# A change to a kernel

A Trainium2 kernel in raw Bass. Each change is traced through the code before it is run; then its result is given, and at the end why.

## The inputs

From the reference program:

~~~python
kernel_name = 'mk_decoder_postln_d2_seqx_r8_7ba2c5'
~~~

The reference program's inputs, by name, type and shape:

~~~text
x: float32 [4, 256, 128]
ctx_512: float32 [4, 1601, 64]
L0_attn_Wq: float32 [128, 128]
L0_attn_bq: float32 [128]
L0_attn_Wk: float32 [128, 128]
L0_attn_bk: float32 [128]
L0_attn_Wv: float32 [128, 128]
L0_attn_bv: float32 [128]
L0_attn_Wo: float32 [128, 128]
L0_attn_bo: float32 [128]
L0_xattn_Wk: float32 [128, 128]
L0_xattn_bk: float32 [128]
L0_xattn_Wq: float32 [128, 128]
L0_xattn_bq: float32 [128]
L0_xattn_Wv: float32 [128, 128]
L0_xattn_bv: float32 [128]
L0_xattn_Wck: float32 [64, 128]
L0_xattn_bck: float32 [128]
L0_xattn_Wcq: float32 [128, 128]
L0_xattn_bcq: float32 [128]
L0_xattn_Wcv: float32 [64, 128]
L0_xattn_bcv: float32 [128]
L0_xattn_Wp: float32 [128, 128]
L0_xattn_bp: float32 [128]
L0_ffn_Wg: float32 [8, 128]
L0_ffn_W1: float32 [8, 256, 128]
L0_ffn_b1: float32 [8, 256]
L0_ffn_W2: float32 [8, 256, 128]
L0_ffn_b2: float32 [8, 256]
L0_ffn_W3: float32 [8, 128, 256]
L0_ffn_b3: float32 [8, 128]
L1_attn_w_in: float32 [128, 256]
L1_attn_b_in: float32 [256]
L1_attn_w_gx: float32 [8, 32, 16]
L1_attn_b_gx: float32 [128]
L1_attn_w_ga: float32 [8, 32, 16]
L1_attn_b_ga: float32 [128]
L1_attn_a_real_param: float32 [128]
L1_attn_a_imag_param: float32 [128]
L1_attn_w_out: float32 [256, 128]
L1_attn_b_out: float32 [128]
L1_xattn_Wq: float32 [128, 128]
L1_xattn_bq: float32 [128]
L1_xattn_Wk: float32 [64, 128]
L1_xattn_bk: float32 [128]
L1_xattn_Wv: float32 [64, 128]
L1_xattn_bv: float32 [128]
L1_ffn_w1_w: float32 [512, 128]
L1_ffn_w1_s: float32 [512]
L1_ffn_w2_w: float32 [512, 128]
L1_ffn_w2_s: float32 [512]
L1_ffn_h1_w: float32 [512, 512]
L1_ffn_h1_s: float32 [512]
L1_ffn_h2_w: float32 [512, 512]
L1_ffn_h2_s: float32 [512]
L1_ffn_w3_w: float32 [128, 512]
L1_ffn_w3_s: float32 [128]
~~~

## The kernel

This version passes the check below. Parts that the changes do not touch are left out, as marked.

~~~python
from contextlib import ExitStack
import numpy as np
import concourse.bass as bass
from concourse import mybir
ALU = mybir.AluOpType
ACT = mybir.ActivationFunctionType
AX = mybir.AxisListType
F32 = mybir.dt.float32
BF16 = mybir.dt.bfloat16
F32R = mybir.dt.float32r
U32 = mybir.dt.uint32
NB, TQ, C = 4, 256, 128
T = NB * TQ
H, HD = 16, 8
TK, CC = 1601, 64
NKT = (TK + 127) // 128
KLAST = TK - 128 * (NKT - 1)
NG = H // 4
NU = NB * NG
NST = NKT + 2
ROWS = 6 * HD
KROWS = ROWS + 2
GROUP = 64
VW = HD + 1
E, DFF = 8, 256
HID = 512
CH = 512
NCH = T // CH
# ... lines 29 to 32 left out
SLOTS = 4
# ... lines 34 to 37 left out
EXP_LN = "natural_log_exp_and_others"
# ... lines 39 to 42 left out
    at, views = 0, []
# ... lines 44 to 57 left out
def decoder_program(nc, a, out):
    persistent = ExitStack()
    with persistent:
# ... lines 61 to 65 left out
        def sems(stack, *names):
            made = [sem_owner[0].enter_context(nc.semaphore(n)) for n in names]
            if sem_owner[0] is first_sems:
                first_named.extend(made)
            return made
        X = keep("X", [C, T])
        R = keep("R", [C, T])
        base = keep("base", [128, a["base"].shape[1]])
        mean_out, averager, ident, biases = columns_of(base, [C, C, 128, len(BIAS_COLUMNS)])
        ctx_t = keep("ctx_t", [128, NB, TK])
        col = {n: biases[:, i:i + 1] for i, n in enumerate(BIAS_COLUMNS)}
        kc_scr = nc.dram_tensor("kc_scr", [3, NB, 128, TK], BF16).ap()
        xs_scr = {n: nc.dram_tensor(f"{n}_scr", [NB, 6, 128, TQ], BF16).ap() for n in ("ks", "qs", "qc")}
        exp_scr = nc.dram_tensor("exp_scr", [E, 2, 128, 3 * DFF], F32).ap()
        comb_scr = nc.dram_tensor("comb_scr", [E, T], F32).ap()
        def ln_parts(stack, tag, psum_c, psum_v, r_ready, apart=False, buffers=None):
            sq, lnv, rstd = buffers or [stack.enter_context(nc.sbuf_tensor(f"{tag}_{n}", [C, T], F32)) for n in ("sq", "ln", "rstd")]
# ... lines 83 to 115 left out
        def slot(name, shape, dt):
            return slots_scope.enter_context(nc.sbuf_tensor(name, shape, dt))
        kc = [slot(f"kc{s}", [128, 2, TK], BF16) for s in range(SLOTS)]
        ks = [slot(f"ks{s}", [128, 2, TQ], BF16) for s in range(SLOTS)]
        qq = [slot(f"qq{s}", [128, 2, 2, TQ], BF16) for s in range(SLOTS)]
        masks_b = slot("masks_b", [128, 3, 2, 128], BF16)
# ... lines 122 to 124 left out
        def held(scope, name, shape, dt=F32):
            return scope.enter_context(nc.sbuf_tensor(name, shape, dt))
# ... lines 127 to 135 left out
        with ExitStack() as first_scope:
            att_w = held(first_scope, "att_w", [128, a["att_w"].shape[1]])
            qt, kt, qsq, ksq = (held(first_scope, n, [C, T]) for n in ("qt", "kt", "qsq", "ksq"))
            ksum = held(first_scope, "ksum", [128, 8])
            v0 = held(first_scope, "v0", [128, 8, C + 1])
            e1 = held(first_scope, "e1", [128, 2, 2 * TQ])
            p0 = held(first_scope, "p0", [128, NB, 2 * TQ])
            rden = held(first_scope, "rden", [128, 8])
            masks_f = held(first_scope, "masks_f", [128, 3, 2, 128])
            ln1_buffers = [held(first_scope, f"ln1_{n}", [C, T]) for n in ("ln", "rstd")]
        o_all = held(outputs_scope, "o_all", [128, NU, 2 * TQ])
        with ExitStack() as st:
            prob = held(st, "prob", [128, P_RING, 4, TQ])
            with ExitStack() as parts_scope:
                proj_w = held(parts_scope, "proj_w", [128, a["proj_w"].shape[1]])
                hi, mid, low = (held(parts_scope, n, [C, 2, TK], BF16) for n in ("hi", "mid", "low"))
# ... lines 152 to 155 left out
            vst = held(st, "vst", [128, NB, NG, NKT, 4 * VW])
            vss = held(st, "vss", [128, NB, NG, 2, 4 * VW])
# ... lines 158 to 160 left out
            ps = st.enter_context(nc.psum_tensor("ps1", [128, 8, 512], F32))
            s1 = ps[:, 4:8, :].rearrange("p (n e) k -> p n e k", e=2)
            s2 = ps[:, 0:S2_RING, :]
            o_ps = ps[:, S2_RING, :]
            wq0, wk0, wv0, wo0, bv0, half_neg, neg_col = columns_of(att_w, [C] * 6 + [1])
# ... lines 166 to 183 stand in the diff
            X_KINDS = ("qc", "qs", "ks")
            x_out = {n: sems(st, *[f"{n}_out{b}" for b in range(NB)]) for n in X_KINDS}
            SLOT_INC, SELF_INC, MAX_INC = 16 * 8, 16 * 4, 16 * 4
            (den_in, den_done, s1_ready, s1_read, pm_done, nm_ready, m1_done, mrow_ready, s2_ready, exp_done, av_done,
             o_zero, o_copied) = sems(st, "den_in", "den_done", "s1_ready", "s1_read", "pm_done", "nm_ready",
# ... lines 189 to 195 stand in the diff
            for gi, (kind, n) in enumerate(groups):
# ... lines 197 to 204 stand in the diff
                if kind == "kc":
                    return [buf[:, n % 2, c0:c0 + w] for buf in (hi, mid, low)]
                if kind == "ks":
                    return [xk[:, part, c0:c0 + w] for part in range(3)]
                return [xq[:, part, ("qc", "qs").index(kind), c0:c0 + w] for part in (1, 2, 0)]
# ... lines 210 to 220 stand in the diff
                else:
                    engine.wait_ge(v_act, n - DVE_VALUES + 1)
            by_chunk = ps[:, 4:8, :].rearrange("p (c k) n -> p c k n", k=2)
            pe_ln, pe_ln2, act_ln, act_ln2, dve_ln, x_ready = ln_parts(st, "ln1", by_chunk[:, :, 0], by_chunk[:, :, 1], g_r,
                                                                       buffers=(qsq, *ln1_buffers))
            s1_order = []
            for m in range(NU):
# ... lines 228 to 242 left out
            def head_rows(e, rows=ROWS):
                return slice(GROUP * e, GROUP * e + rows)
# ... lines 245 to 257 stand in the diff
                            at, row = GROUP * e, 32 * g + 16 * e
                            for part, r0, copies in ((0, 0, 3), (1, 3, 2), (2, 5, 1)):
                                src = kc_scr[part, b, row:row + 16, :].rearrange("(c j) t -> c (j t)", j=2)
                                sp.dma_start(kc[s][at + HD * r0:at + HD * (r0 + copies)],
                                             src.unsqueeze(0).to_broadcast([copies, HD, 2 * TK])).then_inc(slot_in[s], 16)
                    def split_out(kind, b):
                        j = last_piece[groups.index((kind, b // 2))]
                        sp.wait_ge(j_hi, j + 1)
                        sp.wait_ge(j_mid, j + 1)
                        sp.wait_ge(*lows(j))
                        q = slice(b * TQ, (b + 1) * TQ)
# ... lines 269 to 276 left out
                    def load_split(kind, m):
                        s, b, g = m % SLOTS, m // NG, m % NG
                        if g == 0:
                            sp.wait_ge(x_out[kind][b], 16 * 3)
                        for e in range(2):
                            at, row = GROUP * e, 32 * g + 16 * e
                            dst = ks[s][at:at + ROWS] if kind == "ks" else qq[s][at:at + ROWS, ("qc", "qs").index(kind)]
                            src = xs_scr[kind][b, :, row:row + 16, :].rearrange("r (c j) t -> r c (j t)", j=2)
                            sp.dma_start(dst, src).then_inc(slot_in[s] if kind == "qc" else self_in[s], 16)
                    def max_rows(m):
                        s = m % SLOTS
                        sp.wait_ge(mrow_ready, m + 1)
                        for e in range(2):
                            for part in range(2):
# ... lines 291 to 327 stand in the diff
                            if m:
                                sp.wait_ge(av_done, NST * m)
                            load_context(n)
                            for kind in X_KINDS:
                                load_split(kind, n)
                    sp.wait_ge(o_copied, NU - 1)
                    sp.dma_start(den[:, 0, :], o_all[HD:128:32, 0:NU - 1, :]).then_inc(den_in, 16)
                    sp.wait_ge(den_done, 5)
                    for part in range(3):
                        sp.dma_start(rden_rows[4 * part:4 * part + 4, 0:NU - 1, :], den_part[:, part, :]).then_inc(rden_in, 16)
# ... lines 338 to 364 stand in the diff
                            pool.wait_ge(parts_left[r], 32 * (e // 2))
                        pool.dma_start(raw[r][:], a["wexp"][e, :, 0:3 * DFF]).then_inc(raw_in, 16)
# ... lines 367 to 371 left out
                        for part, src in enumerate((raw_high[r], raw_low[r])):
                            pool.dma_start(exp_scr[e, part], src[:].bitcast(F32)).then_inc(parts_left[r], 16)
# ... lines 374 to 377 left out
                def _(pe):
                    def keys(j):
                        gi, c0, w = pieces[j]
                        kind, n = groups[gi]
                        if j >= 2:
                            pe.wait_ge(j_rem, j - 1)
                        if kind == "kc":
                            pe.wait_ge(ld_ctx[n], 16)
                            pe.matmul(ps[:, j % 2, 0:w], wck, ctx_t[:, n, c0:c0 + w], start=True, stop=True).then_inc(j_ps, 1)
                        else:
                            pe.wait_ge(x_ready, n + 1)
                            pe.matmul(ps[:, j % 2, 0:w], wx[kind], X[:, c0:c0 + w], start=True, stop=True).then_inc(j_ps, 1)
                    def values(n):
# ... lines 391 to 396 left out
                        for i in range(count):
                            if t0 is None:
                                last = pe.matmul(ps[:, 2 + n % 2, i * w:(i + 1) * w],
                                                 X[:, (2 * b + i) * 128:(2 * b + i + 1) * 128], wv_x, start=True, stop=True)
# ... lines 401 to 403 left out
                                last = pe.matmul(ps[0:k, 2 + n % 2, i * w:(i + 1) * w],
                                                 ctx_t[:, b, t * 128:t * 128 + k], wcv, start=True, stop=True)
# ... lines 406 to 411 stand in the diff
                                      start=True, stop=False)
                            last = pe.matmul(o, half_neg, qsq[:, q], start=False, stop=True)
# ... lines 414 to 419 stand in the diff
                                                 p0[:, b, t * TQ + i * 128:t * TQ + (i + 1) * 128], v0[:, 2 * b + t, :],
                                                 start=(t == 0), stop=(t == 1))
                        last.then_inc(g_o, 1)
                    def turn(c):
                        pe.wait_ge(g_otok, 2 * c + 2)
                        for i in range(4):
                            last = pe.transpose(ps[:, 4 + 2 * c, i * 128:(i + 1) * 128], o_tok[:, 4 * c + i, :], ident)
                        last.then_inc(g_t, 1)
                    def project(c):
# ... lines 429 to 493 stand in the diff
                            done = pe.matmul(o, ident_b[rows, half, :], mask[rows, half, :].unsqueeze(1).to_broadcast([64, 2, 128]),
                                             start=False, stop=(half == 1), skip_group_check=True)
                        return done
                    def score_part(m, i, e):
# ... lines 498 to 500 left out
                        if i < 12:
                            jt, c = i // 3, i % 3
                            j, t = jt // 2, jt % 2
                            return pe.matmul(bank, qq[s][rows, 0, j, t * 128:(t + 1) * 128], kc[s][rows, j, c * 512:(c + 1) * 512],
# ... lines 505 to 549 left out
                    def outputs(n, t):
# ... lines 551 to 570 left out
                    def scores_and_half(g, h):
# ... lines 572 to 587 left out
                        if h == NU * HALVES:
                            turn_maxima(NU - 1)
# ... lines 590 to 624 stand in the diff
                        act.wait_ge(j_ps, j + 1)
                        wait_parts_left(act, j)
                        if kind == "kc":
                            act.activation(parts_of(j)[0], ps[:, j % 2, 0:w], ACT.Copy).then_inc(j_hi, 1)
                        else:
                            act.activation(parts_of(j)[0], ps[:, j % 2, 0:w], ACT.Identity,
                                           bias=col[x_bias[kind]]).then_inc(j_hi, 1)
                    def middle(j):
                        act.wait_ge(j_rem, j + 1)
                        act.activation(parts_of(j)[1], rem[:, j % 2, 0:pieces[j][2]], ACT.Copy).then_inc(j_mid, 1)
                    def values(n):
                        act.wait_ge(v_ps, n + 1)
                        b, t0, count = values_order[n]
                        k = 128 if t0 + count < NKT else KLAST
# ... lines 639 to 644 stand in the diff
                                           ACT.Exp, bias=ksum[:, 2 * b + t:2 * b + t + 1], scale=2.0).then_inc(g_e1, 1)
                        act.wait_ge(g_e1, 2 * (b + 1))
                        act.activation(p0[:, b, :], e1[:, b % 2, :], ACT.Exp).then_inc(g_p, 1)
# ... lines 648 to 688 stand in the diff
                    for g in range(NU * NST):
                        n, t = g // NST, g % NST
# ... lines 691 to 693 left out
                        for e in range(2):
                            k = 2 * g + e
                            if e == 0 and g >= P_RING:
                                act.wait_ge(av_done, g - P_RING + 1)
                            act.wait_ge(s2_ready, k + 1)
# ... lines 699 to 716 stand in the diff
                        dve.wait_ge(j_hi, j + 1)
                        if j >= 2:
                            dve.wait_ge(j_mid, j - 1)
                            dve.wait_ge(*lows(j - 2))
                        high = parts_of(j)[0]
                        if kind == "kc":
                            dve.tensor_tensor(rem[:, j % 2, 0:w], ps[:, j % 2, 0:w], high, ALU.subtract).then_inc(j_rem, 1)
                        else:
                            dve.scalar_tensor_tensor(out=rem[:, j % 2, 0:w], in0=ps[:, j % 2, 0:w], scalar=col[x_bias[kind]],
                                                     in1=high, op0=ALU.add, op1=ALU.subtract).then_inc(j_rem, 1)
                    def low_part(j):
                        dve.wait_ge(j_mid, j + 1)
                        dve.tensor_tensor(parts_of(j)[2], rem[:, j % 2, 0:pieces[j][2]], parts_of(j)[1],
                                          ALU.subtract).then_inc(x_low, 1)
                    def values(n):
                        dve.wait_ge(v_ps, n + 1)
                        if values_order[n][0] == "x":
                            b = values_order[n][1]
                            dve.tensor_tensor(vss[:, b], ps[:, 2 + n % 2, 0:2 * H * VW].rearrange(
                                "p (t g n) -> p g t n", t=2, g=NG), bv_x.rearrange("p (g n) -> p g n", g=NG).unsqueeze(
                                    2).to_broadcast([128, NG, 2, 4 * VW]), ALU.add).then_inc(v_sb, 1)
                            return
                        b, t0, count = values_order[n]
                        k = 128 if t0 + count < NKT else KLAST
                        dve.tensor_copy(vst[0:k, b, :, t0:t0 + count, :], ps[0:k, 2 + n % 2, 0:count * H * VW].rearrange(
                            "p (t g n) -> p g t n", t=count, g=NG)).then_inc(v_sb, 1)
                    def divide(b):
                        o = ps[:, 4 + b, 0:2 * (C + 1)].rearrange("p (i n) -> p i n", i=2)
                        dve.wait_ge(g_o, b + 1)
                        dve.reciprocal(rden[:, 2 * b:2 * b + 2].unsqueeze(2), o[:, :, C:C + 1]).then_inc(g_rden, 1)
                        dve.wait_ge(g_rden, b + 1)
                        dve.tensor_tensor(o_tok[:, 2 * b:2 * b + 2, :], o[:, :, 0:C],
                                          rden[:, 2 * b:2 * b + 2].unsqueeze(2).to_broadcast([128, 2, C]),
                                          ALU.mult).then_inc(g_otok, 1)
                    def residual(c):
                        dve.wait_ge(g_wo, c + 1)
# ... lines 753 to 795 stand in the diff
                        banks = s1[:, n % 2, :, :]
                        if i < 12:
                            jt, c = i // 3, i % 3
                            dve.tensor_reduce(pm[:, m % 2, c, :, jt], banks, AX.X, ALU.max).then_inc(s1_read, 1)
                        elif i == 12:
                            dve.tensor_reduce(pm[:, m % 2, 3, :, :], banks[:, :, 0:4 * KLAST].rearrange("p e (i n) -> p e i n", i=4),
                                              AX.X, ALU.max).then_inc(s1_read, 1)
# ... lines 803 to 819 left out
                    for m in range(NU):
                        for i in range(HALVES):
# ... lines 822 to 829 stand in the diff
                            dve.memset(o_ps, 0.0).then_inc(o_zero, 1)
                    row(NU - 1)
                    dve.wait_ge(den_in, 16)
                    reciprocals(dve, den, den_part, den_done)
        def right(name, shape, dt=F32):
            return persistent.enter_context(nc.sbuf_tensor(name, shape, dt, side="right"))
        up_w = [[right(f"up_{part}{s}", [128, 2 * DFF], F32R) for part in ("high", "low")] for s in range(2)]
        down_w = [[right(f"down_{part}{s}", [128, DFF], F32R) for part in ("high", "low")] for s in range(2)]
        exp_bias = [right(f"exp_bias{s}", [128, 2 * (DFF // 128)]) for s in range(2)]
        up_in, down_in = ([persistent.enter_context(nc.semaphore(f"{n}_in{s}")) for s in range(2)] for n in ("up", "down"))
# ... lines 840 to 842 left out
def emit_rest(nc, a, out, keep, sems, first_sems, first_named, ln_parts, X, R, ctx_t, col, o_all, scopes, later, rden_rows, rden_in, experts, b3,
# ... lines 844 to 846 left out
    def load_up(sp, e, s):
        for part in range(2):
            src = parts_of_all[part, bass.ds(e, 1), :, 0:2 * DFF].rearrange("o p n -> (o p) n")
            sp.dma_start(up_w[s][part][:].bitcast(F32), src).then_inc(up_in[s], 16)
        sp.dma_start(exp_bias[s][:], a["wexp"][bass.ds(e, 1), :, 3 * DFF:].rearrange("o p n -> (o p) n")).then_inc(up_in[s], 16)
    def load_down(sp, e, s):
        for part in range(2):
            src = parts_of_all[part, bass.ds(e, 1), :, 2 * DFF:].rearrange("o p n -> (o p) n")
            sp.dma_start(down_w[s][part][:].bitcast(F32), src).then_inc(down_in[s], 16)
    with ExitStack() as st:
        def sb(name, shape, dt=F32):
            return st.enter_context(nc.sbuf_tensor(name, shape, dt))
# ... lines 859 to 874 left out
        ps = st.enter_context(nc.psum_tensor("ps3", [128, 8, 512], F32))
# ... lines 876 to 878 left out
        pe_ln, pe_ln2, act_ln, act_ln2, dve_ln, x_ready = ln_parts(st, "ln2", ps[:, 4:6, :], ps[:, 6:8, :], r_ready)
# ... lines 880 to 997 left out
    with ExitStack() as st:
        def sb(name, shape, dt=F32):
            return st.enter_context(nc.sbuf_tensor(name, shape, dt))
# ... lines 1001 to 1007 left out
        hh = [sb(f"hh_{part}", [128, 4, CH], F32R) for part in ("high", "low")]
        xa = [sb(f"x4_{part}", [C, T], F32R) for part in ("high", "low")]
        ps = st.enter_context(nc.psum_tensor("ps4", [128, 8, 512], F32))
# ... lines 1011 to 1013 left out
        pe_ln, pe_ln2, act_ln, act_ln2, dve_ln, x_ready = ln_parts(st, "ln3", ps[:, 0:2, :], ps[:, 2:4, :], r_ready)
# ... lines 1015 to 1150 left out
                        def low_part(k):
                            dve.wait_ge(high_done, n + (s * NT + k + 1))
                            dve.tensor_tensor(hh[1][:, k, :], whole[:, k, :], hh[0][:, k, :],
                                              ALU.subtract).then_inc(h_done, 1)
# ... lines 1155 to 1165 left out
    with ExitStack() as st:
        def sb(name, shape, dt=F32):
            return st.enter_context(nc.sbuf_tensor(name, shape, dt))
# ... lines 1169 to 1172 left out
        v.update(t5=v["thi"], t6=v["tlo"], sq=v["ga"], carry=carry)
# ... lines 1174 to 1176 left out
        ps = st.enter_context(nc.psum_tensor("ps5", [128, 8, 512], F32))
# ... lines 1178 to 1180 left out
        pe_ln, pe_ln2, act_ln, act_ln2, dve_ln, x_ready = ln_parts(st, "ln4", ps[:, 0:2, :], ps[:, 2:4, :], r_ready)
# ... lines 1182 to 1334 left out
    with ExitStack() as st:
        def sb(name, shape, dt=F32):
            return st.enter_context(nc.sbuf_tensor(name, shape, dt))
# ... lines 1338 to 1344 left out
        qk_high, qk_low = (sb(f"qk_{part}", [2 * CC, T], F32R) for part in ("high", "low"))
# ... lines 1346 to 1352 left out
        rden = sb("rden6", [C, 2, TQ])
        att = sb("att6", [C, 2, TQ])
        s1 = st.enter_context(nc.psum_tensor("s1_6", [128, 4, 512], F32))
# ... lines 1356 to 1362 left out
        pe_ln, pe_ln2, act_ln, act_ln2, dve_ln, x_ready = ln_parts(st, "ln5", s1[:, 0:2, :], s1[:, 2:4, :], r_ready)
# ... lines 1364 to 1431 left out
                def outputs(b, p):
                    k = b * PAIRS + p
                    pe.wait_ge(exp_done, k + 1)
                    for t in range(2 * p, min(2 * p + 2, NKT)):
                        m = 128 if t < NKT - 1 else KLAST
                        last = pe.matmul(o_ps[0:CC + 1, 0:TQ], ctx_k[0:m, b, t, :], prob[0:m, k % 3, t % 2, :],
                                         start=(t == 0), stop=(t == NKT - 1))
                    last.then_inc(av_done, 1)
# ... lines 1440 to 1544 left out
    with ExitStack() as st:
        def sb(name, shape, dt=F32):
            return st.enter_context(nc.sbuf_tensor(name, shape, dt))
        NM = HID // 128
        xa = [sb(f"x7_{n}", [C, T], F32R) for n in ("high", "low")]
# ... lines 1550 to 1553 left out
        place += [[sb(f"h_{part}{n}", [128, NM, CH], F32R) for part in ("high", "low")] for n in (1, 2)]
# ... lines 1555 to 1557 left out
        ps = st.enter_context(nc.psum_tensor("ps7", [128, 8, 512], F32))
# ... lines 1559 to 1561 left out
        pe_ln, pe_ln2, act_ln, _, dve_ln, x_ready, act_log, act_exp = ln_parts(
            st, "ln6", ps[:, 2:4, :], ps[:, 4:6, :], r_ready, apart=True)
# ... lines 1564 to 1677 left out
BIAS_COLUMNS = ("bq0", "bk0", "bo0", "bks", "bqs", "bqc", "bp", "eps", "a_real", "one", "b_in0", "b_in1", "bgx", "bga",
# ... lines 1679 to 1701 left out
        bias = value_columns(f[name][None])
# ... lines 1703 to 1757 left out
    for n, src in (("s1", "w1_s"), ("s2", "w2_s"), ("sh1", "h1_s"), ("sh2", "h2_s")):
# ... lines 1759 to 1774 left out
~~~

## The check

Each version is built for the chip and then run in the instruction-level simulator with its race detector on. The run must end, and the outputs must be finite and agree with the reference within bounds. A version can fail by a data race, a semaphore race, a deadlock, NaN or inf, wrong values, a read of memory that it has not written, or a refusal by the build. The simulator fills memory that was never written with NaN and refuses most reads of bytes that still belong to an earlier tile.

## Change 1, to the kernel above

~~~diff
--- before.py
+++ after.py
@@ -166,18 +166,19 @@
             wck, wx_ks, wx_qs, wx_qc, wcv, wv_x, bv_x = columns_of(proj_w, [C] * 4 + [H * VW] * 3)
             o_tok = qt[:].rearrange("p (t n) -> p t n", t=8)
             o_chan = kt
-            (ld_att, ld_base, ld_proj, ld_x, ones_set, filled, masks_cast) = sems(
-                st, "ld_att", "ld_base", "ld_proj", "ld_x", "ones_set", "filled", "masks_cast")
+            (ld_qk, ld_att, ld_bias, ld_base, ld_proj, ones_set, filled, masks_cast) = sems(
+                st, "ld_qk", "ld_att", "ld_bias", "ld_base", "ld_proj", "ones_set", "filled", "masks_cast")
+            ld_x = sems(st, "ld_x0", "ld_x1")
             ld_masks, later_in, raw_in, *parts_left = (persistent.enter_context(nc.semaphore(n)) for n in (
                 "ld_masks", "later_in", "raw_in", "parts_left0", "parts_left1"))
+            j_out = [persistent.enter_context(nc.semaphore(n)) for n in ("j_out0", "j_out1")]
             ld_ctx = sems(st, *[f"ld_ctx{b}" for b in range(NB)])
-            (g_qk, g_qk_sb, g_sq, g_ksum, g_ksum_sb, g_v, g_v_sb, g_s, g_e1, g_p, g_o, g_rden, g_otok, g_t, g_ochan,
+            (g_qk, g_qk_sb, g_ksq, g_qsq, g_ksum, g_ksum_sb, g_v, g_v_sb, g_s, g_e1, g_p, g_o, g_rden, g_otok, g_t, g_ochan,
              g_wo, g_r) = sems(st, *[f"g_{n}" for n in (
-                 "qk", "qk_sb", "sq", "ksum", "ksum_sb", "v", "v_sb", "s", "e1", "p", "o", "rden", "otok", "t", "ochan",
+                 "qk", "qk_sb", "ksq", "qsq", "ksum", "ksum_sb", "v", "v_sb", "s", "e1", "p", "o", "rden", "otok", "t", "ochan",
                  "wo", "r")])
             (j_ps, j_hi, j_rem, j_mid, c_low, x_low, v_ps, v_sb, v_act) = sems(
                 st, "j_ps", "j_hi", "j_rem", "j_mid", "c_low", "x_low", "v_ps", "v_sb", "v_act")
-            j_out = sems(st, "j_out0", "j_out1")
             slot_in = sems(st, *[f"slot_in{s}" for s in range(SLOTS)])
             self_in = sems(st, *[f"self_in{s}" for s in range(SLOTS)])
             max_in = sems(st, *[f"max_in{s}" for s in range(SLOTS)])
@@ -189,7 +190,7 @@
                                                "m1_done", "mrow_ready", "s2_ready", "exp_done", "av_done", "o_zero", "o_copied")
             rden_in = persistent.enter_context(nc.semaphore("rden_in"))
             (raw_split,) = sems(st, "raw_split")
-            groups = [("kc", 0), ("kc", 1), ("qc", 0), ("qs", 0), ("ks", 0), ("qc", 1), ("qs", 1), ("ks", 1), ("kc", 2), ("kc", 3)]
+            groups = [("kc", 0), ("qc", 0), ("qs", 0), ("ks", 0), ("qc", 1), ("qs", 1), ("ks", 1), ("kc", 1), ("kc", 2), ("kc", 3)]
             wx = {"ks": wx_ks, "qs": wx_qs, "qc": wx_qc}
             x_bias = {"ks": "bks", "qs": "bqs", "qc": "bqc"}
             pieces = []
@@ -197,8 +198,7 @@
                 pieces += [(gi, c0, min(512, TK - c0)) for c0 in range(0, TK, 512)] if kind == "kc" else [(gi, n * CH, CH)]
             last_piece = [max(j for j, p in enumerate(pieces) if p[0] == gi) for gi in range(len(groups))]
             is_ctx = [groups[p[0]][0] == "kc" for p in pieces]
-            X_PIECES = [j for j in range(len(pieces)) if not is_ctx[j]]
-            LATE = X_PIECES[-1] + 1
+            FIRST_X, SECOND_X, SECOND_KEYS, LATE_KEYS = 4, 7, 10, 14
             def parts_of(j):
                 gi, c0, w = pieces[j]
                 kind, n = groups[gi]
@@ -210,11 +210,14 @@
             def wait_parts_left(engine, j):
                 if is_ctx[j] and groups[pieces[j][0]][1] >= 2:
                     engine.wait_ge(j_out[groups[pieces[j][0]][1] % 2], 16 * 3)
+            def low_on_dve(j):
+                return FIRST_X <= j < SECOND_X
             def lows(j):
-                return (c_low if is_ctx[j] else x_low), sum(is_ctx[i] == is_ctx[j] for i in range(j + 1))
+                return (x_low if low_on_dve(j) else c_low), sum(low_on_dve(i) == low_on_dve(j) for i in range(j + 1))
             ctx_values = {b: [(b, t0, min(3, NKT - t0)) for t0 in range(0, NKT, 3)] for b in range(NB)}
-            values_order = [*ctx_values[0], *ctx_values[1], *[("x", b) for b in range(NB)], *ctx_values[2], *ctx_values[3]]
+            values_order = [*ctx_values[0], *[("x", b) for b in range(NB)], *ctx_values[1], *ctx_values[2], *ctx_values[3]]
             DVE_VALUES = 1 + max(n for n, v in enumerate(values_order) if v[0] == "x")
+            LATE_VALUES = DVE_VALUES + 3
             def wait_values_out(engine, n):
                 if n < DVE_VALUES:
                     engine.wait_ge(v_sb, n + 1)
@@ -245,13 +248,6 @@
             with nc.Block() as block:
                 @block.sync
                 def _(sp):
-                    def parts_out(b):
-                        j = last_piece[groups.index(("kc", b))]
-                        sp.wait_ge(j_hi, j + 1)
-                        sp.wait_ge(j_mid, j + 1)
-                        sp.wait_ge(*lows(j))
-                        for part, src in enumerate((hi, mid, low)):
-                            sp.dma_start(kc_scr[part, b], src[:, b % 2, :]).then_inc(j_out[b % 2], 16)
                     def load_context(m):
                         s, b, g = m % SLOTS, m // NG, m % NG
                         for e in range(2):
@@ -291,37 +287,31 @@
                                 at = GROUP * e + ROWS + part
                                 sp.dma_start(qq[s][at:at + 1, :, :, :].rearrange("o k j (t q) -> o (k j t) q", t=2),
                                              mrow[s][8 * e:8 * e + 8, part, :]).then_inc(max_in[s], 16)
-                    sp.dma_start(X[:], a["x_t"]).then_inc(ld_x, 16)
-                    sp.dma_start(att_w[:], a["att_w"]).then_inc(ld_att, 16)
-                    sp.dma_start(base[:], a["base"]).then_inc(ld_base, 16)
-                    parts_out(0)
+                    for c in range(NCH):
+                        at = slice(c * CH, (c + 1) * CH)
+                        sp.dma_start(X[:, at], a["x_t"][:, at]).then_inc(ld_x[c], 16)
+                    sp.dma_start(biases, a["base"][:, 3 * C:]).then_inc(ld_bias, 16)
+                    sp.dma_start(att_w[:, 2 * C:], a["att_w"][:, 2 * C:]).then_inc(ld_att, 16)
+                    sp.dma_start(base[:, 0:3 * C], a["base"][:, 0:3 * C]).then_inc(ld_base, 16)
                     sp.wait_ge(filled, 2 * SLOTS)
                     sp.wait_ge(j_out[0], 16 * 3)
                     load_context(0)
-                    load_context(1)
-                    parts_out(1)
                     split_out("qc", 0)
                     split_out("qs", 0)
                     load_split("qc", 0)
                     split_out("ks", 0)
                     load_split("qs", 0)
                     load_split("ks", 0)
-                    for kind in X_KINDS:
-                        load_split(kind, 1)
-                    parts_out(2)
-                    for kind in X_KINDS:
-                        split_out(kind, 1)
-                    load_context(2)
-                    for kind in X_KINDS:
-                        load_split(kind, 2)
+                    for m in (1, 2):
+                        load_context(m)
+                        for kind in X_KINDS:
+                            load_split(kind, m)
                     for m in range(NU):
                         max_rows(m)
                         n = m + SLOTS - 1
-                        if m == 0:
-                            parts_out(3)
-                            for b in range(2, NB):
-                                for kind in X_KINDS:
-                                    split_out(kind, b)
+                        if m < 3:
+                            for kind in X_KINDS:
+                                split_out(kind, m + 1)
                         if n < NU:
                             if n % NG == 0:
                                 sp.wait_ge(j_out[n // NG % 2], 16 * 3 * (n // NG // 2 + 1))
@@ -338,27 +328,38 @@
                     sp.wait_ge(rden_in, 48)
                 @block.gpsimd
                 def _(pool):
-                    pool.dma_start(masks_f[:], a["masks"]).then_inc(ld_masks, 16)
                     for s in range(SLOTS):
                         pool.memset(kc[s][:], 1.0).then_inc(filled, 1)
                         pool.memset(ks[s][:], 1.0).then_inc(filled, 1)
+                    pool.dma_start(masks_f[:], a["masks"]).then_inc(ld_masks, 16)
                     pool.wait_ge(filled, 2 * SLOTS)
-                    pool.wait_ge(ld_masks, 16)
-                    pool.tensor_copy(masks_b[:], masks_f[:]).then_inc(masks_cast, 1)
-                    pool.wait_ge(masks_cast, 1)
                     def low_part(j):
                         wait_parts_left(pool, j)
                         pool.wait_ge(j_mid, j + 1)
                         pool.tensor_tensor(parts_of(j)[2], rem[:, j % 2, 0:pieces[j][2]], parts_of(j)[1],
                                            ALU.subtract).then_inc(c_low, 1)
+                    def parts_out(b):
+                        j = last_piece[groups.index(("kc", b))]
+                        pool.wait_ge(j_hi, j + 1)
+                        pool.wait_ge(j_mid, j + 1)
+                        pool.wait_ge(*lows(j))
+                        for part, src in enumerate((hi, mid, low)):
+                            pool.dma_start(kc_scr[part, b], src[:, b % 2, :]).then_inc(j_out[b % 2], 16)
                     for j in range(len(pieces)):
-                        if is_ctx[j]:
+                        if not low_on_dve(j):
                             low_part(j)
+                        if j == last_piece[0]:
+                            pool.wait_ge(ld_masks, 16)
+                            pool.tensor_copy(masks_b[:], masks_f[:]).then_inc(masks_cast, 1)
+                            pool.wait_ge(masks_cast, 1)
+                        if j in last_piece and is_ctx[j]:
+                            parts_out(groups[pieces[j][0]][1])
                     pool.dma_start(b3[:], a["b3"]).then_inc(later_in, 16)
                     for n in FOR_BLOCK_3:
                         pool.dma_start(later[n][:], a[n]).then_inc(later_in, 16)
                     for s in range(2):
                         pool.wait_ge(j_out[s], 16 * 6)
+                    pool.wait_ge(v_act, len(values_order) - DVE_VALUES)
                     for e in range(E):
                         r = e % 2
                         if e >= 2:
@@ -406,6 +407,7 @@
                         last.then_inc(v_ps, 1)
                     def scores(b):
                         q = slice(b * TQ, (b + 1) * TQ)
+                        pe.wait_ge(g_qsq, b // 2 + 1)
                         for t in range(2):
                             o = ps[:, 4 + b, t * TQ:(t + 1) * TQ]
                             pe.matmul(o, kt[:, b * TQ + t * 128:b * TQ + (t + 1) * 128], qt[:, q],
@@ -414,6 +416,7 @@
                         last.then_inc(g_s, 1)
                     def attend(b):
                         pe.wait_ge(g_p, b + 1)
+                        pe.wait_ge(g_v_sb, b // 2 + 1)
                         for i in range(2):
                             for t in range(2):
                                 last = pe.matmul(ps[:, 4 + b, i * (C + 1):(i + 1) * (C + 1)],
@@ -429,65 +432,65 @@
                         pe.wait_ge(g_ochan, c + 1)
                         pe.matmul(ps[:, 5 + 2 * c, :], wo0, o_chan[:, c * CH:(c + 1) * CH],
                                   start=True, stop=True).then_inc(g_wo, 1)
-                    pe.wait_ge(ld_x, 16)
+                    def own_values(c):
+                        for t in range(4 * c, 4 * c + 4):
+                            last = pe.matmul(ps[:, 2 + c, (t % 4) * C:(t % 4 + 1) * C],
+                                             X[:, t * 128:(t + 1) * 128], wv0, start=True, stop=True)
+                        last.then_inc(g_v, 1)
+                    def key_norms(c):
+                        pe.wait_ge(g_ksq, c + 1)
+                        for t in range(4 * c, 4 * c + 4):
+                            last = pe.matmul(ps[:, c, t:t + 1], ksq[:, t * 128:(t + 1) * 128], neg_col, start=True, stop=True)
+                        last.then_inc(g_ksum, 1)
+                    pe.wait_ge(ld_qk, 16)
+                    for c in range(NCH):
+                        pe.wait_ge(ld_x[c], 16)
+                        for i, w in enumerate((wq0, wk0)):
+                            pe.matmul(ps[:, 4 + 2 * c + i, :], w, X[:, c * CH:(c + 1) * CH],
+                                      start=True, stop=True).then_inc(g_qk, 1)
                     pe.wait_ge(ld_att, 16)
-                    for i, w in enumerate((wq0, wk0)):
-                        for c in range(NCH):
-                            pe.matmul(ps[:, 4 + 2 * i + c, :], w, X[:, c * CH:(c + 1) * CH],
-                                      start=True, stop=True).then_inc(g_qk, 1)
-                    for t in range(8):
-                        last = pe.matmul(ps[:, 2 + t // 4, (t % 4) * C:(t % 4 + 1) * C],
-                                         X[:, t * 128:(t + 1) * 128], wv0, start=True, stop=True)
-                        if t % 4 == 3:
-                            last.then_inc(g_v, 1)
+                    own_values(0)
+                    key_norms(0)
+                    scores(0)
+                    own_values(1)
+                    scores(1)
+                    key_norms(1)
                     pe.wait_ge(ld_proj, 16)
                     pe.wait_ge(ones_set, 1)
+                    pe.wait_ge(g_ksum_sb, 2)
                     keys(0)
+                    attend(0)
+                    scores(2)
+                    attend(1)
+                    scores(3)
                     keys(1)
-                    pe.wait_ge(g_v_sb, 2)
-                    pe.wait_ge(g_sq, 4)
-                    for t in range(8):
-                        last = pe.matmul(ps[:, 3, t:t + 1], ksq[:, t * 128:(t + 1) * 128], neg_col, start=True, stop=True)
-                    last.then_inc(g_ksum, 1)
-                    scores(0)
-                    values(0)
-                    pe.wait_ge(g_ksum_sb, 1)
-                    for b in range(1, NB):
-                        scores(b)
-                        values(b)
-                    keys(2)
-                    attend(0)
-                    keys(3)
-                    attend(1)
-                    values(4)
-                    attend(2)
-                    attend(3)
                     pe.wait_ge(ld_base, 16)
                     turn(0)
-                    values(5)
+                    attend(2)
+                    project(0)
+                    attend(3)
+                    pe_ln(0)
+                    keys(2)
                     turn(1)
+                    pe_ln2(0)
+                    project(1)
+                    keys(3)
+                    pe_ln(1)
+                    values(0)
+                    pe_ln2(1)
                     keys(4)
-                    project(0)
-                    values(6)
-                    project(1)
                     keys(5)
-                    pe_ln(0)
-                    values(7)
-                    pe_ln(1)
-                    keys(6)
-                    pe_ln2(0)
-                    values(8)
-                    pe_ln2(1)
-                    keys(7)
-                    keys(8)
+                    values(1)
+                    for i in range(3):
+                        keys(6 + i)
+                        values(2 + i)
                     keys(9)
-                    values(9)
-                    keys(10)
-                    keys(11)
                     for i in range(4):
-                        values(10 + i)
-                        if i < 2:
-                            keys(12 + i)
+                        values(5 + i)
+                    for i in range(4):
+                        keys(SECOND_KEYS + i)
+                        if i < 3:
+                            values(DVE_VALUES + i)
                     def add_mask(o, mask, e):
                         rows = slice(GROUP * e, GROUP * (e + 1))
                         for half in range(2):
@@ -590,35 +593,33 @@
                     pe.wait_ge(masks_cast, 1)
                     for h in range(HALVES + S1_LEAD):
                         half(h)
-                        if LATE + h < len(pieces):
-                            keys(LATE + h)
-                        if DVE_VALUES + h < len(values_order):
-                            values(DVE_VALUES + h)
+                        if LATE_KEYS + h < len(pieces):
+                            keys(LATE_KEYS + h)
+                        if LATE_VALUES + h < len(values_order):
+                            values(LATE_VALUES + h)
                     pe.wait_ge(j_rem, len(pieces))
                     for n in (DVE_VALUES - 1, len(values_order) - 1):
                         wait_values_out(pe, n)
                     for g in range(NU * NST):
                         scores_and_half(g, g + HALVES + S1_LEAD)
-                        if g:
-                            outputs((g - 1) // NST, (g - 1) % NST)
-                    outputs(NU - 1, NST - 1)
+                        if g >= 2:
+                            outputs((g - 2) // NST, (g - 2) % NST)
+                    for t in (NST - 2, NST - 1):
+                        outputs(NU - 1, t)
                 @block.scalar
                 def _(act):
+                    act.dma_start(att_w[:, 0:2 * C], a["att_w"][:, 0:2 * C]).then_inc(ld_qk, 16)
+                    act.preload_act_table_set(EXP_LN)
+                    act.wait_ge(ld_x[1], 16)
                     act.dma_start(proj_w[:], a["proj_w"]).then_inc(ld_proj, 16)
                     for b in range(NB):
                         act.dma_start(ctx_t[0:CC, b, :], a["ctx_t"][:, b, :]).then_inc(ld_ctx[b], 16)
-                    act.preload_act_table_set(EXP_LN)
-                    act.wait_ge(ld_base, 16)
-                    for i in range(4):
-                        act.wait_ge(g_qk, i + 1)
-                        dst, c = (qt, kt)[i // 2], i % 2
-                        act.activation(dst[:, c * CH:(c + 1) * CH], ps[:, 4 + i, :], ACT.Identity,
-                                       bias=col[("bq0", "bk0")[i // 2]]).then_inc(g_qk_sb, 1)
-                    for i in (2, 3, 0, 1):
-                        act.wait_ge(g_qk_sb, i + 1)
-                        src, dst, c = (qt, kt)[i // 2], (qsq, ksq)[i // 2], i % 2
-                        act.activation(dst[:, c * CH:(c + 1) * CH], src[:, c * CH:(c + 1) * CH],
-                                       ACT.Square).then_inc(g_sq, 1)
+                    act.wait_ge(ld_bias, 16)
+                    for c in range(NCH):
+                        for i, (dst, bias) in enumerate(((qt, "bq0"), (kt, "bk0"))):
+                            act.wait_ge(g_qk, 2 * c + i + 1)
+                            act.activation(dst[:, c * CH:(c + 1) * CH], ps[:, 4 + 2 * c + i, :], ACT.Identity,
+                                           bias=col[bias]).then_inc(g_qk_sb, 1)
                     def high(j):
                         gi, c0, w = pieces[j]
                         kind, b = groups[gi]
@@ -639,6 +640,7 @@
                         act.activation(vst[0:k, b, :, t0:t0 + count, :], ps[0:k, 2 + n % 2, 0:count * H * VW].rearrange(
                             "p (t g n) -> p g t n", t=count, g=NG), ACT.Copy).then_inc(v_act, 1)
                     def numerators(b):
+                        act.wait_ge(g_ksum_sb, b // 2 + 1)
                         act.wait_ge(g_s, b + 1)
                         for t in range(2):
                             act.activation(e1[:, b % 2, t * TQ:(t + 1) * TQ], ps[:, 4 + b, t * TQ:(t + 1) * TQ],
@@ -648,41 +650,39 @@
                     def turned(c):
                         act.wait_ge(g_t, c + 1)
                         act.activation(o_chan[:, c * CH:(c + 1) * CH], ps[:, 4 + 2 * c, :], ACT.Copy).then_inc(g_ochan, 1)
+                    numerators(0)
+                    numerators(1)
                     high(0)
+                    numerators(2)
+                    middle(0)
+                    numerators(3)
                     high(1)
-                    act.wait_ge(g_ksum_sb, 1)
-                    numerators(0)
-                    middle(0)
-                    numerators(1)
+                    turned(0)
                     middle(1)
-                    numerators(2)
-                    numerators(3)
+                    act_ln(0)
                     high(2)
+                    turned(1)
                     middle(2)
+                    act_ln2(0)
                     high(3)
+                    act_ln(1)
                     middle(3)
-                    turned(0)
-                    turned(1)
+                    act_ln2(1)
                     high(4)
-                    middle(4)
-                    act_ln(0)
-                    high(5)
-                    act_ln(1)
-                    middle(5)
-                    act_ln2(0)
-                    high(6)
-                    act_ln2(1)
-                    middle(6)
-                    high(7)
-                    for j in range(8, LATE):
+                    for j in range(5, SECOND_KEYS):
                         middle(j - 1)
                         high(j)
-                    for i in range(len(values_order) - DVE_VALUES):
-                        if LATE + i <= len(pieces):
-                            middle(LATE + i - 1)
-                        if LATE + i < len(pieces):
-                            high(LATE + i)
-                        values(DVE_VALUES + i)
+                    for i in range(4):
+                        middle(SECOND_KEYS + i - 1)
+                        high(SECOND_KEYS + i)
+                        if i < 3:
+                            values(DVE_VALUES + i)
+                    for i in range(len(values_order) - LATE_VALUES):
+                        if LATE_KEYS + i <= len(pieces):
+                            middle(LATE_KEYS + i - 1)
+                        if LATE_KEYS + i < len(pieces):
+                            high(LATE_KEYS + i)
+                        values(LATE_VALUES + i)
                     def copy_out(n):
                         act.wait_ge(av_done, NST * (n + 1))
                         act.activation(o_all[:, n, :], o_ps, ACT.Copy).then_inc(o_copied, 1)
@@ -699,18 +699,25 @@
                             act.activation(prob[0:p, g % P_RING, 2 * e:2 * e + 2, q0:TQ],
                                            s2[0:p, k % S2_RING, 0:2 * w].rearrange("p (i q) -> p i q", i=2),
                                            ACT.Exp, scale=SCALE).then_inc(exp_done, 1)
-                            if t == 1 and e == 0 and n:
+                            if t == 1 and e == 1 and n:
                                 copy_out(n - 1)
                     copy_out(NU - 1)
                 @block.vector
                 def _(dve):
                     dve.memset(ctx_t[CC:128], 1.0).then_inc(ones_set, 1)
                     dve.memset(v0[:, :, C:C + 1], 1.0)
-                    dve.wait_ge(ld_att, 16)
-                    for i in range(2):
-                        dve.wait_ge(g_v, i + 1)
-                        dve.tensor_tensor(v0[:, 4 * i:4 * i + 4, 0:C], ps[:, 2 + i, :].rearrange("p (t n) -> p t n", t=4),
+                    def squares(c):
+                        at = slice(c * CH, (c + 1) * CH)
+                        dve.wait_ge(g_qk_sb, 2 * c + 2)
+                        dve.tensor_tensor(ksq[:, at], kt[:, at], kt[:, at], ALU.mult).then_inc(g_ksq, 1)
+                        dve.tensor_tensor(qsq[:, at], qt[:, at], qt[:, at], ALU.mult).then_inc(g_qsq, 1)
+                    def own_values(c):
+                        dve.wait_ge(g_v, c + 1)
+                        dve.tensor_tensor(v0[:, 4 * c:4 * c + 4, 0:C], ps[:, 2 + c, :].rearrange("p (t n) -> p t n", t=4),
                                           bv0.unsqueeze(1).to_broadcast([128, 4, C]), ALU.add).then_inc(g_v_sb, 1)
+                    def key_norms(c):
+                        dve.wait_ge(g_ksum, c + 1)
+                        dve.tensor_copy(ksum[:, 4 * c:4 * c + 4], ps[:, c, 4 * c:4 * c + 4]).then_inc(g_ksum_sb, 1)
                     def rest(j):
                         gi, c0, w = pieces[j]
                         kind, b = groups[gi]
@@ -753,43 +760,42 @@
                         dve.scalar_tensor_tensor(out=R[:, c * CH:(c + 1) * CH], in0=ps[:, 5 + 2 * c, :],
                                                  scalar=col["bo0"], in1=X[:, c * CH:(c + 1) * CH],
                                                  op0=ALU.add, op1=ALU.add).then_inc(g_r, 1)
+                    dve.wait_ge(ld_att, 16)
+                    squares(0)
+                    own_values(0)
+                    key_norms(0)
+                    squares(1)
+                    own_values(1)
+                    key_norms(1)
+                    divide(0)
                     rest(0)
+                    divide(1)
                     rest(1)
-                    dve.wait_ge(g_ksum, 1)
-                    dve.tensor_copy(ksum[:], ps[:, 3, 0:8]).then_inc(g_ksum_sb, 1)
-                    for n in range(4):
-                        values(n)
-                    divide(0)
+                    divide(2)
+                    residual(0)
+                    divide(3)
                     rest(2)
-                    divide(1)
+                    residual(1)
+                    dve_ln(0)
                     rest(3)
-                    values(4)
-                    divide(2)
-                    divide(3)
-                    values(5)
-                    residual(0)
+                    values(0)
+                    dve_ln(1)
                     rest(4)
-                    values(6)
-                    residual(1)
                     rest(5)
-                    values(7)
+                    low_part(4)
+                    values(1)
                     rest(6)
-                    dve_ln(0)
-                    values(8)
-                    dve_ln(1)
-                    rest(7)
-                    rest(8)
-                    values(9)
+                    low_part(5)
+                    values(2)
+                    low_part(6)
+                    for i in range(2):
+                        rest(7 + i)
+                        values(3 + i)
                     rest(9)
-                    low_part(8)
-                    rest(10)
-                    low_part(9)
-                    for i in range(3):
-                        rest(11 + i)
-                        low_part(10 + i)
-                        values(10 + i)
-                    low_part(13)
-                    values(13)
+                    for i in range(4):
+                        values(5 + i)
+                    for i in range(4):
+                        rest(SECOND_KEYS + i)
                     def reduce_half(m, i):
                         n = s1_at[m, i]
                         dve.wait_ge(s1_ready, n + 1)
@@ -822,8 +828,8 @@
                             reduce_half(m, i)
                             if m and i == 0:
                                 row(m - 1)
-                            if m == 0 and LATE + i < len(pieces):
-                                rest(LATE + i)
+                            if m == 0 and LATE_KEYS + i < len(pieces):
+                                rest(LATE_KEYS + i)
                         combine(m)
                         if m == 0:
                             dve.wait_ge(v_act, len(values_order) - DVE_VALUES)
~~~

### Trace

1. The diff in order.
   - Semaphores: `ld_x` is split in two, `ld_qk` and `ld_bias` are new, `g_sq` becomes `g_ksq`/`g_qsq`, and `j_out` becomes persistent.
   - `groups`, `values_order`, `low_on_dve`, `lows` and the cut points are renumbered.
   - SP: loads are split, `parts_out` is dropped, and `split_out` for b=1..3 moves to m=0..2.
   - Pool: takes `parts_out`, a later mask cast and a `v_act` wait.
   - PE: Q/K banks become 4+2c+i, key norms use banks 0/1, block order changes, and `outputs` lags by two.
   - ACT: loses the squares, reorders, and `copy_out` moves to e=1.
   - DVE: gains `squares`, `own_values` and `key_norms`, and reorders.

2. Numbering. TK=1601 gives four pieces per context. kc0 is 0–3, the chunk-0 x pieces are 4–6, the chunk-1 x pieces are 7–9, kc1 is 10–13, kc2 is 14–17 and kc3 is 18–21. This agrees with 4, 7, 10, 14. Values: ctx0 is 0–4, x is 5–8, ctx1 is 9–13, ctx2 is 14–18 and ctx3 is 19–23. `DVE_VALUES` is 9 and `LATE_VALUES` is 12. `lows(6)` is `x_low` 3, `lows(7)` is `c_low` 5 and `lows(3)` is `c_low` 4. DVE runs `low_part` for 4, 5, 6; Pool runs the others.

3. Are loaded bytes read early? `wq0, wk0` are columns 0:2C, waited as `ld_qk`; each X half has its own `ld_x[c]`. `wv0`, `half_neg` and `neg_col` follow `pe.wait_ge(ld_att, 16)`. ACT waits `ld_bias` before `bq0`. DVE's `bo0` read follows `g_qk_sb`, which ACT raises after that wait. `ident`, `mean_out` and `averager` are used after `ld_base`. The base layout puts the biases at 3*128, as the new slices assume.

4. PSUM at the start. Q/K of chunk 0 use banks 4 and 5, of chunk 1 banks 6 and 7. `scores(0)` overwrites bank 4 and `scores(1)` bank 5 after `g_qsq` 1; DVE raises that after `g_qk_sb` 2, so ACT has read both. `scores(2)` needs `g_qsq` 2, hence `g_qk_sb` 4. Key norms of chunk 0 go to bank 0 columns 0–3, of chunk 1 to bank 1 columns 4–7. `keys(0)` waits `g_ksum_sb` 2, which frees both banks. The Trainium skill's PSUM page says `first_mm` clears bits and not data, so single-shot columns survive neighbours' starts. `values(0)` in bank 2 follows `attend(2)`, which waits `g_v_sb` 2. These close.

5. Aliases. `o_tok` is `qt`: `divide(0)` writes columns 0–255, read earlier by `scores(0)` and `squares(0)`; scores 2 and 3 read 512 and up. `o_chan` is `kt`: `turned(0)` writes 0–511 after `turn(0)`, which follows `scores(3)` on PE. The LN reuse of `qsq` follows `g_r`, after all scores. `project(0)` writes bank 5 after `g_otok` 2 frees it; `pe_ln(0)` takes bank 4 after `g_ochan` 1 and bank 5 is read out by `residual(0)` under `g_r`. Chunk 1 repeats this with 6 and 7.

6. Does the first stage deadlock?
   - ACT `numerators(0)` and `(1)` need `g_ksum_sb` 1 and `g_s` 2, both reached before PE waits for anything they produce.
   - `high(0)` needs `keys(0)`, which precedes `attend(0)`. `numerators(2)` needs `scores(2)`, after `attend(0)`, with `g_p` 1.
   - `middle(0)` needs `rest(0)`, which follows `divide(0)`. `numerators(3)` needs `scores(3)`, after `attend(1)`, with `g_p` 2.
   - `turn(0)` needs `divide(1)`; `residual(0)` needs `project(0)`, after `attend(2)` with `g_p` 3.
   - `rest(2)` needs `high(2)`, after `act_ln(0)`; `residual(1)` needs `project(1)`, after `pe_ln2(0)`. No cycle appears.
   The body of `ln_parts` is left out, so its own counts under the new interleaving cannot be checked.

7. Middle trips. DVE runs rest 4, rest 5, low 4, values 1, rest 6, low 5, values 2, low 6. ACT runs high 4, middle 4, high 5, middle 5, high 6. `rest(6)` waits `lows(4)`=1, already raised by `low_part(4)`. `rest(8)` waits `lows(6)`=3, raised. `rest(9)` waits `c_low` 5, Pool's low 7, which needs `middle(7)`; that comes after `high(7)`. For the evacuations, `values(11)` on PE needs `v_act` 1, which ACT's `values(9)` gives.

8. Last trips. PE issues `keys(14..21)` and `values(12..23)` in the half loop; ACT's loop has 12 trips, with `middle` to 21 and `values` to 23. DVE does rest 14–21 within unit 0. ACT's `high(14)` waits `j_out[0]` 48 and `high(18)` waits `j_out[1]` 48, from parts 0 and 1. `v_act` totals 15, the count DVE and Pool wait for.

9. Could `j_out` be a semaphore race now that Pool issues the DMAs? Part 2 increments `j_out[0]` only after Pool's `low_part(14)` has waited for 48, and part 3 likewise with `j_out[1]`. Thus 48 can only mean the first three transfers. The copies are BF16 to BF16, with `j_hi`, `j_mid` and `lows` waited; the DMA page's rule to wait for the full count is followed.

10. SP order. Contexts 0–2 are loaded after `j_out[0]` 48. Unit 4 loads at m=1, unit 8 at m=5 and unit 12 at m=9; their splits issue at m=0, 1 and 2. `max_rows(0)` needs `row(0)`, after a half of unit 1, loaded beforehand.

11. Main loop with lag two. `s2` has three banks if `o_ps` sits below bank 4 (the value is left out). `scores(g)`, e=1, then needs `exp(g-1)`, e=0, which needs `av_done` g-P_RING. PE has issued outputs through g-3 by then, so any ring of two or more suffices. `o_all` and `prob` replace about 46 KiB of the first scope, and `proj_w` comes next while that scope is live; a ring of three (44 KiB) would have overlapped `ln1_rstd`, so the ring is at least four. `copy_out(n-1)` waits `av_done` 15n, given in PE iteration 15n+1, whose scores need only earlier exps. `outputs(n, 0)` comes in iteration 15n+2, after that copy can run. The tail emits t=13 and 14.

12. Does the lag starve slot reuse? Unit 15 loads after `av_done` 180, now given in iteration 181. With 14 halves per unit, its first half falls at g=196 less `S1_LEAD`, well clear. With 13 halves, it would be g=182 less the lead, and a lead of one would deadlock. `HALVES` is left out. The `elif i == 12` with further lines after it, and `masks_cast` waited before the halves, point to a masked self half and so to at least 14. This remains the main doubt.

13. Does anything overlay live bytes? Moving the context values later keeps `proj_w` in use longer, and Pool's new `v_act` wait precedes the `raw` loads. Splits for b=2 and 3 were unordered with `raw` before as well; where `xk` and `xq` sit is left out.

14. Weighing. No printed line gives a certain fault. The riskiest new access is the key-norm use of banks 0 and 1, closed by `pe.wait_ge(g_ksum_sb, 2)` before `keys(0)`. Residual risk lies in the slot timing of step 12 and in the unseen LN counts. The forecast is a pass.

Verdict before the run: it passes the check (chance of passing: 73 in 100).

### Result

The version passed the check. It also gave the right result on a Trainium2 chip.

## Why change 1 passed

A near version failed with a data race:

~~~text
RaceCondition: Single-core race (core 0)
WRITE(raw0) without proper synchronization with prior op READ(proj_w) which is PE instruction #172, but this WRITE is only synchronized with PE instructions through #154. The current op is SDMA packets on SWDGE queue 0 (qPoolDynamic) engines 0,1,2,3,4,5,6,7,8,9,10,11,12,13,14,15 (#18 on engine 0).
Prior Instruction I-903 :  PE Matmult wait:S[ld_ctx3]>=16 out=[dt.float32@ps1_set+1536:[[4096, 65], [1, 144]]] in=[dt.float32@proj_w_set+512:[[944, 128], [1, 144]], dt.float32@ctx_t_set+6339:[[6404, 128], [1, 65]]] start_tensor_calc=True stop_tensor_calc=True tile_size=(128, 128) tile_position=(0, 0)  update:S[v_ps]++1
[cut]
~~~

From that version to this one:

~~~diff
--- before.py
+++ after.py
@@ -360,4 +360,5 @@
                     for s in range(2):
                         pool.wait_ge(j_out[s], 16 * 6)
+                    pool.wait_ge(v_act, len(values_order) - DVE_VALUES)
                     for e in range(E):
                         r = e % 2
~~~

The weak place is Pool's DMA into `raw[0]`, whose bytes the message shows overlapping `proj_w`. PE reads `wcv` from `proj_w` in every context `values(n)`. Waiting for `j_out` at 96 on both semaphores proves only that all key pieces have left. In the half loop `keys(21)` is issued at h=7, while `values(23)` is issued at h=11.

The near version lacked `pool.wait_ge(v_act, len(values_order) - DVE_VALUES)`. Its message names the last context values matmul: bank 3 (offset 1536), 65 partitions, `ld_ctx3`, `v_ps`. That is n=23, and the write to `raw0` was ordered with PE only through #154, before #172.

The added line waits for 24 - 9 = 15. ACT gives the fifteenth `v_act` from `values(23)`, which waits for `v_ps` at 24, so every read of `wcv` has completed.

The old kernel needed no such line. SP issued `parts_out(3)` after `max_rows(0)`, hence after `mrow_ready`, which likely comes from `row(0)` (its body is left out). DVE reaches `row(0)` only after `dve.wait_ge(v_act, len(values_order) - DVE_VALUES)`. So `j_out[1]` at 96 then implied the values were out; moving `parts_out` to Pool removed that implication. The rule, that an overlay write must be ordered after the last read, comes from the message.

The trace in hindsight. The forecast was right, and step 13 met the deciding line: "Pool's new `v_act` wait precedes the `raw` loads". It did not show why `j_out` alone no longer suffices, and step 14 named the key norms in banks 0 and 1 as the riskiest access instead. Step 8's count of 15 for `v_act` is right. Steps 6, 11, 12 and 13 leaned on left-out lines: the body of `ln_parts`, `S2_RING` and `P_RING`, `HALVES` and `S1_LEAD`, and the placement of `xk` and `xq`. The pass settles those doubts for this version: no deadlock in the slot reuse, and no race that the detector reports.

To carry over. When a DMA issue moves to another engine's queue, list what its old position behind other waits implied for later users of its semaphore. Here the last reads of a buffer about to be overlaid then needed a wait of their own.
